# A change to a kernel

A Trainium2 kernel in raw Bass. Each change is traced through the code before it is run; then its result is given, and at the end why.

## The inputs

From the reference program:

~~~python
kernel_name = 'mk_gnn_resnorm_d4_gnn_r64_e3e996'
~~~

The reference program's inputs, by name, type and shape:

~~~text
x: float32 [100000, 16]
src: int32 [50000]
dst: int32 [50000]
edge_attr_16: float32 [50000, 16]
edge_type_8: int32 [50000]
L0_gnn_W_msg: float32 [16, 256]
L0_gnn_b_msg: float32 [256]
L0_gnn_W_attn: float32 [16, 256]
L0_gnn_b_attn: float32 [256]
L1_gnn_W_tp: float32 [16, 16, 16]
L1_gnn_weight: float32 [16, 16]
L1_gnn_bias: float32 [16]
L2_gnn_eps1: float32 []
L2_gnn_w1a: float32 [16, 16]
L2_gnn_b1a: float32 [16]
L2_gnn_w1b: float32 [16, 16]
L2_gnn_b1b: float32 [16]
L2_gnn_eps2: float32 []
L2_gnn_w2a: float32 [16, 16]
L2_gnn_b2a: float32 [16]
L2_gnn_w2b: float32 [16, 16]
L2_gnn_b2b: float32 [16]
L3_gnn_edge_emb: float32 [8, 256]
L3_gnn_w_ih: float32 [48, 16]
L3_gnn_w_hh: float32 [48, 16]
L3_gnn_b_ih: float32 [48]
L3_gnn_b_hh: float32 [48]
~~~

## The kernel

This version passes the check below. Parts that the changes do not touch are left out, as marked.

~~~python
from contextlib import ExitStack
import concourse.bass as bass
from concourse import mybir
FP32 = mybir.dt.float32
BF16 = mybir.dt.bfloat16
I32 = mybir.dt.int32
FP16 = mybir.dt.float16
ALU = mybir.AluOpType
ACT = mybir.ActivationFunctionType
AX = mybir.AxisListType.X
P = 128
F = 16
N_NODES = 100000
N_EDGES = 50000
TYPES = 8
SLOTS = 56
NODE_TILE = P * SLOTS
NODE_TILES = -(-N_NODES // NODE_TILE)
NP = NODE_TILES * NODE_TILE
PACK = P // F
PACKS = SLOTS // PACK
W = SLOTS * F
ET = 512
TILES = -(-N_EDGES // ET)
EP = TILES * ET
SUB = ET // P
# ... lines 27 to 34 left out
SG = 8
# ... lines 36 to 41 left out
LOOP_FROM, LOOP_TO, DEPTH = 6, TILES - 4, 5
# ... lines 43 to 56 left out
def build_program(nc, x, ef, wlog, repcon, src_t, dst_t, next_t, src_row, dst_row, prev_row, type_row, first_row,
                  const, par, par16, block_node, out):
    assert EP % G == 0 and GROUPS % 2 == 0 and TILES % 2 == 0 and NODE_TILES % 2 == 0
    ctx = ExitStack()
    with ctx:
        def sb(name, shape, dt=FP32):
            return ctx.enter_context(nc.sbuf_tensor(name, shape, dt))
# ... lines 64 to 120 left out
        xidx = sb("xidx", [P, 2 * SUB], I32)
        fidx = [sb(f"fidx{b}", [P, SUB], I32) for b in range(2)]
        xg = sb("xg", [P, 2 * SUB, F])
        xq = sb("xq", [P, 2 * SUB, PARTS, F])
# ... lines 125 to 128 left out
        hS, ww, lnd, inv = halves[0:4]
        e1, rat = halves[4:6], halves[6:8]
        LONG = CH * (ET + 1)
        longs = [arena[:, 8 * UNIT + k * LONG:8 * UNIT + (k + 1) * LONG] for k in range(9)]
        uu, dd, den, num = (longs[2 * k:2 * k + 2] for k in range(4))
        qq = longs[8]
        by_half = lambda t: t.rearrange("p (h e) -> p h e", h=CH)
        body = lambda t: by_half(t)[:, :, 1:ET + 1]
        lead = lambda t: by_half(t)[:, :, 0:1]
        final = lambda t: by_half(t)[:, :, ET:ET + 1]
        at_mx = (N_UNITS - 2) * UNIT
        mx = [arena[:, at_mx + b * (UNIT + 2):at_mx + (b + 1) * (UNIT + 2)].rearrange("p (h e) -> p h e", h=CH)
              for b in range(2)]
        fts = [sb(f"fts{b}", [P, SUB * F]) for b in range(2)]
        kcol = [sb(f"kcol{b}", [P, GJ], I32) for b in range(2)]
        kcf = [sb(f"kcf{b}", [P, GJ]) for b in range(2)]
        cnt = [sb(f"cnt{b}", [P, GJ]) for b in range(2)]
        kdf = sb("kdf", [P, GJ])
        kmd = sb("kmd", [P, GJ])
        sidx = [sb(f"sidx{b}", [P, GJ], I32) for b in range(2)]
        y_last = [sb(f"y_last{b}", [P, P]) for b in range(2)]
        cmb = [sb(f"cmb{b}", [P, GJ, F]) for b in range(2)]
        xin = [sb(f"xin{b}", [P, W]) for b in range(2)]
        ain = [sb(f"ain{b}", [P, W]) for b in range(2)]
        yout = [sb(f"yout{b}", [P, W]) for b in range(2)]
        vv = sb("vv", [P, W])
        xm = sb("xm", [P, W])
        st = sb("st", [P, 6, SLOTS])
        eps_col = sb("eps_col", [P, 1])
        wbk = [sb(f"wb{k}", [P, 4 * F * F]) for k in range(2)]
        bd = [sb(f"bd{k}", [P, P]) for k in range(4)]
        bdg = [sb(f"bdg{k}", [P, 4 * P]) for k in range(2)]
        bgate = sb("bgate", [P, 4, F])
        flat = lambda t: t.rearrange("p a b -> p (a b)")
        tile_of = lambda k: spare[k][:, 0:W]
        krow = [t[:, 0:G].bitcast(I32) for t in ain]
        eqm = [t[:, 0:G] for t in yout]
        y_sum = extra[:, 0:COLS * F]
        red = [extra[:, COLS * F + b * SG * F:COLS * F + (b + 1) * SG * F] for b in range(2)]
        turned_oneh, xblk = ([spare[2 * k + b] for b in range(2)] for k in range(2))
        masked = spare[4]
        rel_row = [spare[5 + b][:, 0:UNIT // 2].bitcast(BF16) for b in range(2)]
# ... lines 171 to 177 stand in the diff
        sq_first = extra[:, 7 * UNIT:7 * UNIT + W]
        rin = [edge_in[:, b * 2 * ET:b * 2 * ET + W] for b in range(2)]
        zz, yy, yT, hT, ex, zc = (tile_of(k) for k in range(3, 9))
        gate_set = [extra[:, 0:4 * UNIT], arena[:, (N_ACC + 1) * UNIT:(N_ACC + 5) * UNIT]]
        gates = [[t[:, a * UNIT:a * UNIT + W] for a in range(4)] for t in gate_set]
        rh, nn, zx = (tile_of(k) for k in (14, 11, 12))
        m_turned, x_turned = [tile_of(13), hT], [yT, rin[0]]
        sT = [spare[4][:, 0:P], spare[4][:, P:2 * P]]
        prod = [spare[5][:, 0:512], spare[5][:, 512:1024]]
        raw, pool_prod = ([spare[a][:, 0:512], spare[a][:, 512:1024], spare[8][:, 512 * k:512 * (k + 1)]]
                          for k, a in enumerate((6, 7)))
# ... lines 189 to 194 stand in the diff
        k_same, k_far, k_m, k_idx = (sem(n) for n in ("k_same", "k_far", "k_m", "k_idx"))
        tables_out, next_in = sem("tables_out"), sem("next_in")
        w_tp, w_made, w_bias = sem("w_tp"), sem("w_made"), sem("w_bias")
        main_in = pair("main_in")
        fidx_made, xidx_made, x_gathered = sem("fidx_made"), sem("xidx_made"), sem("x_gathered")
        xT_ps, xT_sb, h_ps, h_sb, wa_ps, wm_ps = (sem(n) for n in ("xT_ps", "xT_sb", "h_ps", "h_sb", "wa_ps", "wm_ps"))
        e2_done, m_first, m_done, e1_done, w_done, r_done, p_first, q_first = (
            sem(n) for n in ("e2_done", "m_first", "m_done", "e1_done", "w_done", "r_done", "p_first", "q_first"))
        p_done, c_done, q_done, den_done, num_done, ln_done, inv_done, rat_done = (
            sem(n) for n in ("p_done", "c_done", "q_done", "den_done", "num_done", "ln_done", "inv_done", "rat_done"))
        x_cast, split_done, casts = sem("x_cast"), sem("split_done"), sem("casts")
        ft_ps, ft_sb = sem("ft_ps"), sem("ft_sb")
        ft_scattered = pair("ft_scattered")
        sum_in, rel_in, added = pair("sum_in"), pair("rel_in"), [sem(f"added{k}") for k in range(TABLES)]
        y_zero, blk_done, turned_done, expand_ps, masked_done, red_done, y_done_all = (
            sem(n) for n in ("y_zero", "blk_done", "turned_done", "expand_ps", "masked_done", "red_done", "y_done_all"))
        first_in, row_made, counted, v_shift, v_ones, v_n, v_t, v_b, v_idx = (
            sem(n) for n in ("first_in", "row_made", "counted", "v_shift", "v_ones", "v_n", "v_t", "v_b", "v_idx"))
        v_rows, v_rel, v_cast, v_turned, v_off, slots_done, offs_in, src_in, type_in = (
            sem(n) for n in ("v_rows", "v_rel", "v_cast", "v_turned", "v_off", "slots_done", "offs_in",
                             "src_in", "type_in"))
        d_gathered = [sem(f"d_gathered{q}") for q in range(QUEUE)]
        picked, tiles_ready, io_done, mask_done, y_copied = (
            sem(n) for n in ("picked", "tiles_ready", "io_done", "mask_done", "y_copied"))
        oneh_done, placed_done, slot_ps, acc_done = (
            sem(n) for n in ("oneh_done", "placed_done", "slot_ps", "acc_done"))
        kcf_done, eq_done, kdf_done, kmd_done, sidx_done, comb_ps, comb_sb = (
            sem(n) for n in ("kcf_done", "eq_done", "kdf_done", "kmd_done", "sidx_done", "comb_ps", "comb_sb"))
        tmask_done, zt_done, ztT_ps, ztT_sb, ym_ps, msg_done = (
            sem(n) for n in ("tmask_done", "zt_done", "ztT_ps", "ztT_sb", "ym_ps", "msg_done"))
        ACC_ZEROS = 1
        POOL_FROM = TILE_GROUPS + 1
        TYPES_DONE = TILE_GROUPS + TILE_GROUPS % 2
        def slot_sums(k, n):
            if k < DST_PASSES - 1:
                return ps[0] if n % 2 else ps[2]
            return ps[0] if n > TYPES_DONE and n % 2 else ps[2]
        node_in, late_in, stored = pair("node_in"), pair("late_in"), pair("stored")
        v_done, s_own, s_xm, s_sq, s_ln, s_sd, y_done = (
            sem(n) for n in ("v_done", "s_own", "s_xm", "s_sq", "s_ln", "s_sd", "y_done"))
        b_tps, b_tsb, b_ps, b_pool, b_z, b_zb = (
            sem(n) for n in ("b_tps", "b_tsb", "b_ps", "b_pool", "b_z", "b_zb"))
# ... lines 237 to 239 left out
        l_max, l_zc, l_ex, l_se, l_ln, l_t = (sem(n) for n in ("l_max", "l_zc", "l_ex", "l_se", "l_ln", "l_t"))
        u_tps, u_tsb, u_ps, u_g, u_sig, u_rh, u_in, u_n, u_zx, u_zd = (
            sem(n) for n in ("u_tps", "u_tsb", "u_ps", "u_g", "u_sig", "u_rh", "u_in", "u_n", "u_zx", "u_zd"))
# ... lines 243 to 252 left out
        def tiles_for(n):
            return min(-(-SG * (n + 1) // PACKS), NODE_TILES)
# ... lines 255 to 270 left out
        NODE_HALF = NODE_TILES // 2
        def node_steps(eng, step, peeled=1):
            step(0, 0)
            step(0, 1)
            with eng.Fori(1, NODE_HALF - peeled) as i:
                step(i, 0)
                step(i, 1)
            for k in range(NODE_HALF - peeled, NODE_HALF):
                step(k, 0)
                step(k, 1)
        def softmax_steps(eng, step):
            steps(eng, step, 0, LOOP_FROM, LOOP_TO, TILES + DEPTH)
# ... lines 283 to 286 left out
        def rows(table, i, c):
            return table[ntile(2 * i + c), :].rearrange("(g p j) f -> p g (j f)", g=PACKS, p=P)
        def tiled(buf):
            return buf.rearrange("p (g q) -> p g q", g=PACKS)
# ... lines 291 to 307 left out
        node_loads = [[(xin, x), (ain, ft_t)], [(xin, sums[0]), (ain, sums[1]), (rin, sums[2])], [(xin, x2_t)],
                      [(xin, h_t)], [(ain, x3_t)]]
        late_loads = {3: (ain, x2_t), 4: (xin, x3_t)}
        node_store = [None, x2_t, h_t, x3_t, out]
        loads_before = [sum(len(n) for n in node_loads[:k]) * NODE_HALF for k in range(NODE_PHASES + 1)]
        def node_count(ph, i, c):
            return NODE_TILES * ph + 2 * i + c
# ... lines 315 to 318 left out
        def wait_late(eng, ph, i, c):
            eng.wait_ge(late_in[c], 16 * i + 16 * (NODE_HALF * (ph - 3) + 1))
        def wait_loaded(eng, ph, i, c):
            eng.wait_ge(node_in[c % 2], 16 * loads_before[ph] + 16 * len(node_loads[ph]) * (nth(i, c) + 1))
        @block.sync
        def _(sp):
            def wait(sem_, value):
                sp.wait_ge(sem_, value)
                if not static(value):
                    sp.nop(nofuse=True)
# ... lines 329 to 340 left out
            for q in range(SQ):
                sp.dma_start(growt[0:TILES, q * P:(q + 1) * P].bitcast(I32),
                             type_row.rearrange("(q t e) -> q t e", q=SQ, e=P)[q]).then_inc(type_in, 16)
            wait(zero_made, 2)
            wait(k_far, 1)
            sp.dma_start(far_row[0:EP].rearrange("(p c) -> p c", p=P), kt).then_inc(tables_out, 16)
            sp.dma_start(far_row[EP:EP + 1].rearrange("(a n) -> a n", a=1), zero[0:1, 0:1]).then_inc(tables_out, 16)
            wait(row_made, 1)
            sp.dma_start(slot_rows, sl_row[:, :]).then_inc(tables_out, 16)
            wait(tables_out, 48)
            sp.dma_start(offs[:, :], slot_rows.rearrange("(b a) p -> b (a p)", b=1)).then_inc(offs_in, 16)
            wait(v_cast, 4)
            sp.dma_start(rel_t.rearrange("(q p) e -> p q e", p=P), rel_b.rearrange("p (q e) -> p q e", q=SQ)
                         ).then_inc(tables_out, 16)
            def load_step(i, c):
                if inside(i, c, TILES):
                    b = c % 2
                    if later(i, c, 2):
                        wait(wm_ps, 2 * i + c - 1)
                        wait(m_done, 2 * i + c - 1)
# ... lines 361 to 363 left out
                if static(i):
                    for t in range(3 * c, min(3 * c + 3, NODE_TILES)):
                        sp.dma_start(rows(ft_t, 0, t), tiled(zero[:, :])).then_inc(ft_zero, 16)
                if not static(i) and c == 0:
                    for k in range(TABLES):
                        sp.dma_start(sums[k][bass.ds((i - LOOP_FROM // 2) * CLEAR_ROWS, CLEAR_ROWS), :]
                                     .rearrange("(p k) f -> p (k f)", p=P), zero[:, 0:CLEAR_SLOTS * F]
                                     ).then_inc(sums_zero, 16)
            softmax_steps(sp, load_step)
            def node_stage(ph):
                def load_one(i, c, buf, table, done):
                    sp.dma_start(tiled(buf[c][:, :]), rows(table, i, c)).then_inc(done[c], 16)
                def load(i, c):
                    for buf, table in node_loads[ph]:
                        load_one(i, c, buf, table, node_in)
                def load_late(i, c):
                    if ph in late_loads:
                        load_one(i, c, *late_loads[ph], late_in)
                def free(i, c):
                    if ph == 4:
                        wait(u_tps, 2 * i + c + 1)
                    else:
                        wait(g_y, NODE_TILES * (ph - 2) + 2 * i + c + 1)
                def step(i, c):
                    d = (c + 1) % 2
                    i1 = i + (c + 1) // 2
                    if ph >= 2 and inside(i, c + 3, NODE_TILES):
                        free(i1, d)
                        load(i1 + 1, d)
                    wait(y_done, node_count(ph, i, c) + 1)
                    if ph:
                        sp.dma_start(rows(node_store[ph], i, c), tiled(yout[c][:, :])).then_inc(stored[c], 16)
                    if inside(i, c + 2, NODE_TILES):
                        if ph < 2:
                            load(i + 1, c)
                        load_late(i + 1, c)
                for c in range(2):
                    load(0, c)
                    load_late(0, c)
                if ph >= 2:
                    sum_by_destination(ph - 2)
                    free(0, 0)
                    load(1, 0)
                node_steps(sp, step, peeled=2)
                for c in range(2):
# ... lines 409 to 418 stand in the diff
                        return
                    b = c % 2
                    if later(i, c, 2):
                        wait(sidx_done, 2 * i + c - 1)
                    cols = bass.ds((2 * i + c) * GJ, GJ)
                    sp.dma_start(kcol[b][:, :], key_t[:, cols]).then_inc(sum_in[b], 16)
                    sp.dma_start(krow[b], key_row[bass.ds((2 * i + c) * G, G)].rearrange("(a n) -> a n", a=1)
                                 .broadcast_to((P, G))).then_inc(sum_in[b], 16)
                def load_rel(i, c):
                    if not inside(i, c, SLOT_GROUPS):
                        return
                    if later(i, c, 2):
                        wait(turned_done, 2 * i + c - 1)
                    sp.dma_start(rel_row[c % 2], rel_t[bass.ds((2 * i + c) * SG, SG), :]
                                 .rearrange("(a s) e -> a (s e)", a=1).broadcast_to((P, SG * P))
                                 ).then_inc(rel_in[c % 2], 16)
# ... lines 435 to 444 stand in the diff
                    load_nodes(t + 2)
                    if t == 0:
                        load_rel(0, 2)
                        issued = 3
                    for n in first_tile_with(1, t):
                        load_rel(0, n + 3)
                        issued = n + 4
                    if t >= NODE_TILES - 2:
                        load_keys(0, t - NODE_TILES + 2)
                for n in range(issued, AHEAD + 2):
                    load_rel(0, n)
                expand_steps(sp, step)
            def sum_by_destination(k):
                for g in range(TILE_GROUPS):
# ... lines 459 to 466 stand in the diff
            node_stage(1)
            for k in range(DST_PASSES):
                node_stage(k + 2)
        @block.gpsimd
        def _(pool):
            pool.iota(kspare, pattern=[[P, COLS]], base=NP, channel_multiplier=1).then_inc(counted, 1)
            pool.iota(vcnt, pattern=[[1, COLS]], base=0, channel_multiplier=0).then_inc(counted, 1)
            pool.iota(sl_i[:, :], pattern=[[P, SQ]], base=0, channel_multiplier=1).then_inc(counted, 1)
            def row_gathers():
                pool.wait_ge(v_idx, 1)
                for q in range(SQ):
                    pool.indirect_dma_start(grow[:, q * P:(q + 1) * P].bitcast(I32), None,
                                            dst_row.rearrange("(t e) -> t e", e=P),
                                            bass.IndirectOffsetOnAxis(ap=sl_ti[:, q:q + 1], axis=0)
                                            ).then_inc(v_rows, 16)
            def step(i, c):
                if inside(i, c - 5, TILES):
                    b = (c - 5) % 2
                    if not later(i, c - 5, 1):
                        pool.wait_ge(ft_zero, 16 * NODE_TILES)
                    pool.wait_ge(ft_sb, 2 * i + c - 5 + 1)
                    pool.wait_ge(fidx_made, 2 * i + c - 5 + 1)
                    pool.nop(nofuse=True)
                    for k in range(SUB):
                        pool.indirect_dma_start(ft_t, bass.IndirectOffsetOnAxis(ap=fidx[b][:, k:k + 1], axis=0),
                                                fts[b][:, k * F:(k + 1) * F], None).then_inc(ft_scattered[b], 16)
                if c % 2:
                    gather(i, c + 3)
            def gather(i, c):
                if not inside(i, c, TILES):
                    return
                pool.wait_ge(xidx_made, nth(i, c) + 1)
                if later(i, c, 2):
                    pool.wait_ge(split_done, 2 * nth(i, c) - 1)
                pool.nop(nofuse=True)
                for k in range(2 * SUB):
                    pool.indirect_dma_start(xg[:, k, :], None, x,
                                            bass.IndirectOffsetOnAxis(ap=xidx[:, k:k + 1], axis=0)
                                            ).then_inc(x_gathered, 16)
            gather(0, 0)
            row_gathers()
            gather(0, 2)
# ... lines 509 to 511 left out
            def first_adds(n):
# ... lines 513 to 517 left out
                for j in range(SG):
                    if n or j:
                        pool.wait_ge(y_done_all, SG * n + j)
                    o = y_sum[:, bass.ds(at[j], F)]
                    pool.tensor_tensor(o, o, red[n % 2][:, j * F:(j + 1) * F], ALU.add).then_inc(y_done_all, 1)
            def sum_by_source():
                pool.wait_ge(picked, 2)
                pool.wait_ge(y_zero, 2)
                for n in range(AHEAD):
                    first_adds(n)
                pool.wait_ge(sums_zero, 16 * CLEARS * TABLES)
                sent = [0] * TABLES
                for n in range(GROUPS):
                    pool.wait_ge(comb_sb, n + 1)
                    pool.wait_ge(sidx_done, n + 1)
                    for j in range(GJ):
                        k = table_of(n, j)
                        if sent[k]:
                            pool.wait_ge(added[k], 16 * sent[k])
                        sent[k] += 1
                        pool.indirect_dma_start(sums[k],
                                                bass.IndirectOffsetOnAxis(ap=sidx[n % 2][:, j:j + 1], axis=0),
                                                cmb[n % 2][:, j, :], None, compute_op=ALU.add).then_inc(added[k], 16)
            def sum_by_destination(k, table):
                for b in range(2):
                    pool.wait_ge(stored[b], 16 * NODE_HALF * (k + 1))
                for g in range(TILE_GROUPS):
                    n = TILE_GROUPS * k + g
                    if n >= QUEUE:
                        pool.wait_ge(tiles_ready, n - QUEUE + 1)
                    for j in range(SG):
                        t = g * SG + j
                        pool.indirect_dma_start(dy[:, t, :], None, table,
                                                bass.IndirectOffsetOnAxis(ap=srci[:, t:t + 1], axis=0)
                                                ).then_inc(d_gathered[n % QUEUE], 16)
            def bilinear(i, c):
                for g in range(PACKS):
                    n = pack_count(i, c, g)
                    for k in range(1, 4):
                        pool.wait_ge(b_read[k], n + 1)
                        if has_packs_before(i, c, g):
                            pool.wait_ge(b_z, 4 * (n - 1) + k + 1)
                        multiply(pool, pool_prod[k - 1], raw[k - 1], x1_of(i, c), g, k).then_inc(b_pool, 1)
            sum_by_source()
            node_steps(pool, bilinear)
            for k, table in enumerate((x2_t, h_t, x3_t)):
                sum_by_destination(k, table)
            last_pass = SLOT_GROUPS * (DST_PASSES - 1)
            pool.wait_ge(placed_done, last_pass + POOL_FROM)
            for n in range(POOL_FROM, SLOT_GROUPS):
                b = n % 2
                pool.wait_ge(slot_ps, 2 * (last_pass + n - 1))
                pool.wait_ge(y_copied, last_pass + n + 1)
                pool.tensor_tensor(
                    placed[b].rearrange("p (s j f) -> p s j f", s=SG, f=F),
                    jmask[:, n * SG * PACK:(n + 1) * SG * PACK].rearrange("p (s j) -> p s j", s=SG)
# ... lines 574 to 579 stand in the diff
                b = c % 2
                n = 2 * i + c
                if inside(i, c, TILES):
                    if later(i, c, 1):
                        act.wait_ge(m_done, n)
                        act.activation(mx[b][:, :, 0:1], mx[1 - b][:, :, ET:ET + 1], ACT.Copy).then_inc(m_first, 1)
                    act.wait_ge(h_ps, n + 1)
                    if later(i, c, 1):
                        act.wait_ge(e1_done, n)
                    act.activation(flat(hS), ps[2][:, :], ACT.Copy).then_inc(h_sb, 1)
                if inside(i, c - 1, TILES) and later(i, c - 1, 1):
                    act.wait_ge(den_done, n - 1)
                    act.activation(lead(uu[1 - b]), final(den[b]), ACT.Copy).then_inc(p_first, 1)
                    act.wait_ge(num_done, n - 1)
                    act.activation(lead(qq), final(num[b]), ACT.Copy).then_inc(q_first, 1)
                if inside(i, c - 4, TILES):
                    act.wait_ge(ft_ps, 2 * i + c - 4 + 1)
                    if later(i, c - 4, 2):
                        act.wait_ge(ft_scattered[b], 16 * SUB * nth(i, c - 4))
                    act.activation(fts[b][:, :], ps[3][:, 512:512 + SUB * F], ACT.Copy).then_inc(ft_sb, 1)
                    act.activation(fidx[b][:, :], ko[:, bass.ds((2 * i + c - 4) * SUB, SUB)],
                                   ACT.Copy).then_inc(fidx_made, 1)
                if c % 2 == 0:
                    copy_xidx(i, c + 4)
                if inside(i, c - 2, TILES):
                    act.wait_ge(den_done, 2 * i + c - 2 + 1)
                    if later(i, c - 2, 1):
                        act.wait_ge(inv_done, 2 * i + c - 2)
                    act.activation(lnd[:, :, :], body(den[b]), ACT.Ln).then_inc(ln_done, 1)
                    act.wait_ge(ln_done, 2 * i + c - 2 + 1)
                    if later(i, c - 2, 1):
                        act.wait_ge(rat_done, 2 * i + c - 2)
                    act.activation(inv[:, :, :], lnd[:, :, :], ACT.Exp, scale=-1.0).then_inc(inv_done, 1)
                copy_xT(i, c + 1)
                if c % 2 == 0:
                    cast_x(i, c + 2)
                if inside(i, c, TILES):
                    act.wait_ge(w_done, n + 1)
                    if later(i, c, 2):
                        act.wait_ge(num_done, n - 1)
                    act.activation(body(uu[b]), ww[:, :, :], ACT.Relu, scale=-1.0).then_inc(r_done, 1)
                    act.activation(body(dd[b]), ww[:, :, :], ACT.Relu).then_inc(r_done, 1)
# ... lines 622 to 625 left out
            def cast_x(i, c):
                if not inside(i, c, TILES):
                    return
                act.wait_ge(x_gathered, 32 * SUB * (nth(i, c) + 1))
# ... lines 630 to 632 left out
            def copy_xidx(i, c):
                if not inside(i, c, TILES):
                    return
                if later(i, c, 2):
                    act.wait_ge(x_gathered, 32 * SUB * nth(i, c))
                act.activation(xidx[:, :], srci[:, bass.ds((2 * i + c) * SUB, 2 * SUB)], ACT.Copy).then_inc(xidx_made, 1)
            def copy_xT(i, c):
                if not inside(i, c, TILES):
# ... lines 641 to 653 left out
            def norm(ph, i, c, between=None):
                n = node_count(ph, i, c)
                act.wait_ge(s_xm, n + 1)
# ... lines 657 to 665 left out
            def sum_by_source():
# ... lines 667 to 698 left out
                for t in range(NODE_TILES):
# ... lines 700 to 706 left out
                act.wait_ge(y_done, NODE_TILES)
# ... lines 708 to 710 left out
            def sum_by_destination(k):
# ... lines 712 to 714 left out
                if k:
                    act.wait_ge(g_hsb, NODE_TILES * k)
                act.activation(io_p, io_8[:, :], ACT.Copy).then_inc(io_done, 1)
                act.wait_ge(y_done, node_count(k + 2, 0, 0))
                for t in range(NODE_TILES):
                    act.activation(acc[:, t * W:(t + 1) * W], zero[:, :], ACT.Copy)
                act.activation(acc[:, NODE_TILES * W:(BLOCKS + 1) * P], zero[:, 0:(BLOCKS + 1) * P - NODE_TILES * W],
# ... lines 722 to 770 left out
            def copy_turned(i, c, g):
                if not inside(i, c, NODE_TILES):
# ... lines 773 to 779 left out
            def bilinear_pack(i, c, g):
                if not inside(i, c, NODE_TILES):
# ... lines 782 to 797 left out
            node_steps(act, bilinear)
            sum_by_destination(0)
            def gin_turned(q, i, c):
                if not inside(i, c, NODE_TILES):
                    return
                act.wait_ge(g_tps, NODE_TILES * q + 2 * i + c + 1)
                act.activation(yT, ps[0][:, 0:W], ACT.Copy).then_inc(g_tsb, 1)
            def gin_hidden(q, i, c):
                if not inside(i, c, NODE_TILES):
                    return
                n = NODE_TILES * q + 2 * i + c
# ... lines 809 to 815 left out
            node_steps(act, gin)
# ... lines 817 to 828 left out
            node_steps(act, gin_out)
            sum_by_destination(2)
            def gru(i, c):
                n = 2 * i + c
                act.wait_ge(u_g, PACKS * (n + 1))
                act.activation(gates[c][0], gates[c][0], ACT.Sigmoid).then_inc(u_sig, 1)
                act.activation(gates[c][1], gates[c][1], ACT.Sigmoid).then_inc(u_sig, 1)
                act.wait_ge(u_in, n + 1)
                act.activation(nn, gates[c][2], ACT.Tanh).then_inc(u_n, 1)
                gru_turned(i, c + 2)
                norm(4 - 1, i, c)
            def gru_turned(i, c):
                if not inside(i, c, NODE_TILES):
# ... lines 842 to 850 left out
            node_steps(act, gru)
        @block.tensor
        def _(pe):
# ... lines 854 to 861 left out
            def turn_slots():
                pe.wait_ge(v_cast, 3)
                pe.wait_ge(row_made, 1)
                for q in range(SQ):
                    pe.transpose(ps[1][:, q * P:(q + 1) * P], relp_s[:, q * P:(q + 1) * P], ident)
                    pe.transpose(ps[1][:, 512 + q * P:512 + (q + 1) * P], relj_s[:, q * P:(q + 1) * P], ident)
                    last = pe.transpose(ps[3][:, 512 + q * TILES:512 + (q + 1) * TILES],
                                        type_s[0:TILES, q * P:(q + 1) * P], ident[0:TILES, 0:TILES])
                last.then_inc(v_turned, 1)
            def step(i, c):
                b = c % 2
                n = 2 * i + c
                if inside(i, c - 4, TILES):
# ... lines 875 to 877 left out
                    for k in range(SUB):
# ... lines 879 to 882 left out
                if inside(i, c, TILES):
# ... lines 884 to 891 left out
                    for k, used, made in ((0, w_done, wa_ps), (1, e1_done, wm_ps)):
                        if later(i, c, 1):
                            pe.wait_ge(used, n)
                        elif k == 0:
                            pe.wait_ge(w_made, TYPES)
# ... lines 897 to 904 left out
            def transpose(i, c):
                if not inside(i, c, TILES):
# ... lines 907 to 911 left out
                for k in range(SUB):
                    last = pe.matmul(ps[3][0:PARTS * F, k * P:(k + 1) * P],
                                     high(xq[:, c % 2 * SUB + k, :, :].rearrange("p a f -> p (a f)")), identb[:, :],
# ... lines 915 to 999 left out
            def turn(i, c, g):
                if not inside(i, c, NODE_TILES):
# ... lines 1002 to 1008 left out
                for table in (xin, ain, rin):
                    last = pe.matmul(ps[0][:, 512 * par_:512 * par_ + P], table[c % 2][:, g * P:(g + 1) * P], ident,
                                     start=table is xin, stop=table is rin)
# ... lines 1012 to 1027 left out
            node_steps(pe, bilinear)
            sum_by_destination(0)
            def gin(q, i, c):
                n = NODE_TILES * q + 2 * i + c
# ... lines 1032 to 1045 left out
            node_steps(pe, lambda i, c: gin(0, i, c))
            sum_by_destination(1)
            node_steps(pe, lambda i, c: gin(1, i, c))
            sum_by_destination(2)
            def turn_gates(n):
                if n >= NODE_TILES:
# ... lines 1052 to 1060 left out
            def gru(i, c):
                n = 2 * i + c
                turn_gates(n + 1)
                pe.wait_ge(u_tsb, 2 * (n + 1))
                for g in range(PACKS):
                    bank = ps[2 + g // 2 % 2][:, 512 * (g % 2):512 * (g % 2 + 1)]
                    if g >= 4:
                        pe.wait_ge(u_g, PACKS * n + g - 3)
                    elif later(i, c, 1):
                        pe.wait_ge(u_g, PACKS * n + min(g - 2, 0))
                    pe.matmul(bank, m_turned[c % 2][:, g * P:(g + 1) * P], bdg[0][:, :], start=True, stop=False)
                    pe.matmul(bank, x_turned[c % 2][:, g * P:(g + 1) * P], bdg[1][:, :], start=False, stop=True).then_inc(u_ps, 1)
            wait_sums(pe, 2)
            turn_gates(0)
            for n in range(NODE_TILES):
                gru(0, n)
        @block.vector
        def _(dve):
            def split(i, c):
                if not inside(i, c, TILES):
# ... lines 1081 to 1093 left out
            dve.tensor_scalar(kt, kd, -1.0, -FAR, ALU.add, ALU.mult).then_inc(k_far, 1)
# ... lines 1095 to 1099 left out
            dve.tensor_tensor(vsum, vrow, vcnt, ALU.add).then_inc(v_shift, 1)
# ... lines 1101 to 1106 left out
            dve.tensor_scalar(sl_t[:, :], sl_n[:, :], -1.0, 0.0, ALU.add, ALU.max).then_inc(v_t, 1)
# ... lines 1108 to 1118 left out
            dve.tensor_scalar(sl_tab[:, 2 * SQ:3 * SQ], sl_gi[:, :], 1.0, None, ALU.add).then_inc(v_off, 1)
# ... lines 1120 to 1125 left out
            dve.tensor_tensor(ko, kt2, kdst, ALU.add).then_inc(k_idx, 1)
# ... lines 1127 to 1131 left out
            dve.tensor_copy(type_s[0:TILES, :], growt[0:TILES, :].bitcast(I32)).then_inc(v_cast, 1)
# ... lines 1133 to 1154 left out
            dve.tensor_tensor(flatg[:, 0:32], prm[:, A_BIH:A_BIH + 32], prm[:, A_BHH:A_BHH + 32],
                              ALU.add).then_inc(w_bias, 1)
            dve.tensor_copy(flatg[:, 32:48], prm[:, A_BIH + 32:A_BIH + 48]).then_inc(w_bias, 1)
            dve.tensor_copy(flatg[:, 48:64], prm[:, A_BHH + 32:A_BHH + 48]).then_inc(w_bias, 1)
            dve.tensor_scalar(prm[:, A_EPS1:A_EPS1 + 2], prm[:, A_EPS1:A_EPS1 + 2], 1.0, None,
                              ALU.add).then_inc(w_bias, 1)
# ... lines 1161 to 1193 left out
            def step(i, c):
# ... lines 1195 to 1199 left out
                if inside(i, c, TILES):
# ... lines 1201 to 1207 left out
                    for h in range(CH):
                        last = dve.tensor_tensor_scan(mx[b][:, h, 1:ET + 1], ps[0][:, h * ET:(h + 1) * ET], far[b][:, :],
                                                      mx[b][:, h, 0:1], ALU.max, ALU.add)
# ... lines 1211 to 1214 left out
                    dve.tensor_tensor(ww[:, :, :], e2p, mx[b][:, :, 0:ET], ALU.subtract).then_inc(w_done, 1)
                    dve.wait_ge(wm_ps, n + 1)
                    dve.tensor_tensor(flat(e1[b]), ps[1][:, :], flat(hS), ALU.mult).then_inc(e1_done, 1)
                if inside(i, c - 1, TILES):
# ... lines 1219 to 1227 left out
                    dve.tensor_tensor_scan(den[o], dd[o], uu[o], 0.0, ALU.mult, ALU.add).then_inc(den_done, 1)
# ... lines 1229 to 1231 left out
                    dve.tensor_tensor_scan(num[o], dd[o], qq, 0.0, ALU.mult, ALU.add).then_inc(num_done, 1)
                if inside(i, c - 2, TILES):
# ... lines 1234 to 1249 left out
            def norm(ph, n_norm, i, c, v, between=()):
                n = NODE_TILES * n_norm + 2 * i + c
                dve.wait_ge(v_done, n + 1)
                dve.tensor_reduce(st[:, 0, :], slots(v), AX, ALU.add).then_inc(s_own, 1)
                dve.wait_ge(s_own, 2 * n + 1)
                dve.scalar_tensor_tensor(slots(xm[:, :]), over(st[:, 0, :]), -1.0 / F, slots(v),
                                         ALU.mult, ALU.add).then_inc(s_xm, 1)
# ... lines 1257 to 1259 left out
                dve.tensor_reduce(st[:, 1, :], slots(sq[:, :] if ph else sq_first), AX, ALU.add).then_inc(s_own, 1)
# ... lines 1261 to 1268 left out
            def sum_by_source():
# ... lines 1270 to 1291 left out
                def expand_sum(i, c):
# ... lines 1293 to 1297 left out
                    dve.tensor_reduce(red[b].rearrange("p (s f) -> p s f", s=SG),
                                      masked.rearrange("p (s f j) -> p s f j", s=SG, f=F), AX, ALU.add
                                      ).then_inc(red_done, 1)
                def expand(i, c):
# ... lines 1302 to 1314 left out
                    for j in range(SG):
                        dve.wait_ge(y_done_all, SG * n + j)
                        o = y_sum[:, bass.ds(at[j], F)]
                        dve.tensor_tensor(o, o, red[b][:, j * F:(j + 1) * F], ALU.add).then_inc(y_done_all, 1)
                def keys(i, c):
# ... lines 1320 to 1343 left out
                    dve.tensor_tensor(sidx[b][:, :], kmd[:, :], kcf[b][:, :], ALU.add).then_inc(sidx_done, 1)
# ... lines 1345 to 1351 left out
                for t in range(NODE_TILES):
                    wait_loaded(dve, 0, t // 2, t % 2)
                    dve.tensor_tensor(vv[:, :], xin[t % 2][:, :], ain[t % 2][:, :], ALU.add).then_inc(v_done, 1)
                    ready = first_tile_with(1, t)
                    if ready:
                        norm(0, 0, t // 2, t % 2, vv[:, :],
                             [lambda n=ready[0]: expand_mask(0, n), lambda n=ready[0]: expand_sum(0, n)])
                        expanded = ready[0] + 1
                    else:
                        norm(0, 0, t // 2, t % 2, vv[:, :])
# ... lines 1362 to 1365 left out
            def sum_by_destination(k):
                base = SLOT_GROUPS * k
                typed = k == DST_PASSES - 1
                iota = cst[:, C_IOTA:C_IOTA + TYPES].unsqueeze(1)
                by_slot = lambda t: t.rearrange("p (s q) -> p s q", s=SG)
                dve.wait_ge(io_done, k + 1)
                def place_types(g):
# ... lines 1373 to 1377 left out
                    dve.tensor_tensor(tmask[b][:, :, :], iota.broadcast_to((P, SG, TYPES)),
                                      typ[:, g * SG:(g + 1) * SG].unsqueeze(2).broadcast_to((P, SG, TYPES)),
# ... lines 1380 to 1382 left out
                    dve.tensor_tensor(zt[b].rearrange("p (t k f) -> p t k f", t=SG, f=F),
                                      tmask[b][:, :, :].unsqueeze(3).broadcast_to((P, SG, TYPES, F)),
                                      dy[:, g * SG:(g + 1) * SG, :].unsqueeze(2).broadcast_to((P, SG, TYPES, F)),
# ... lines 1386 to 1405 left out
                def collect(i, c):
# ... lines 1407 to 1410 left out
                    for j in range(SG):
# ... lines 1412 to 1415 left out
                        dve.tensor_tensor(o, o, slot_sums(k, c)[:, j * P:(j + 1) * P], ALU.add).then_inc(acc_done, 1)
# ... lines 1417 to 1436 left out
            dve.tensor_tensor(jmask.rearrange("p (s j) -> p s j", j=PACK),
                              cst[:, C_IOTA:C_IOTA + TYPES].unsqueeze(1).broadcast_to((P, slot_count, PACK)),
# ... lines 1439 to 1441 left out
            def first_pair(i, c, g):
                if not inside(i, c, NODE_TILES):
# ... lines 1444 to 1449 left out
            def bilinear_pack(i, c, g):
                if not inside(i, c, NODE_TILES):
# ... lines 1452 to 1454 left out
                for k in range(PACK // 2):
# ... lines 1456 to 1460 left out
                    dve.tensor_reduce(slots(zz)[:, s0:s0 + 2, :],
                                      ([prod[n_par(c, g)]] + pool_prod)[k].rearrange("p (s w u) -> p s w u", s=2, u=F),
                                      AX, ALU.add).then_inc(b_z, 1)
            def bilinear(i, c):
# ... lines 1465 to 1468 left out
                dve.tensor_tensor(slots(zz), slots(zz),
                                  prm[:, A_BTP:A_BTP + F].unsqueeze(1).broadcast_to((P, SLOTS, F)),
                                  ALU.add).then_inc(b_zb, 1)
                dve.wait_ge(b_zb, m + 1)
                dve.tensor_tensor(vv[:, :], zz, x1_of(i, c), ALU.add).then_inc(v_done, 1)
                norm(1, 1, i, c, vv[:, :], [lambda g=g: bilinear_pack(i, c + 1, g) for g in range(2)])
# ... lines 1475 to 1477 left out
            node_steps(dve, bilinear)
            sum_by_destination(0)
            def gin_ahead(q, ph, i, c):
                if not inside(i, c, NODE_TILES):
                    return
                n = NODE_TILES * q + 2 * i + c
# ... lines 1484 to 1486 left out
                dve.scalar_tensor_tensor(yy, xin[c % 2][:, :], prm[:, A_EPS1 + q:A_EPS1 + q + 1], acc_of(i, c),
                                         ALU.mult, ALU.add).then_inc(g_y, 1)
            def gin(q, ph, i, c, dst):
                n = NODE_TILES * q + 2 * i + c
# ... lines 1491 to 1493 left out
                dve.tensor_tensor(slots(dst), slots(ps[2][:, 0:W]),
                                  prm[:, a:a + F].unsqueeze(1).broadcast_to((P, SLOTS, F)),
                                  ALU.add).then_inc(g_o, 1)
                dve.wait_ge(g_o, n + 1)
            def gin_first(i, c):
                gin_ahead(0, 2, i, c + 1)
                gin(0, 2, i, c, zz)
                wait_yout(2, i, c)
                dve.tensor_scalar(yout[c][:, :], zz, 0.0, None, ALU.max).then_inc(y_done, 1)
            wait_sums(dve, 0)
            gin_ahead(0, 2, 0, 0)
            node_steps(dve, gin_first)
            sum_by_destination(1)
            def gin_second(i, c):
                gin(1, 3, i, c, zz)
                n = 2 * i + c
                dve.tensor_reduce(st[:, 4, :], slots(zz), AX, ALU.max).then_inc(l_max, 1)
                dve.wait_ge(l_max, n + 1)
                dve.tensor_tensor(slots(zc), slots(zz), over(st[:, 4, :]), ALU.subtract).then_inc(l_zc, 1)
                gin_ahead(1, 3, i, c + 1)
                dve.wait_ge(l_ex, n + 1)
                dve.tensor_reduce(st[:, 4, :], slots(ex), AX, ALU.add).then_inc(l_se, 1)
                dve.wait_ge(l_zc, n + 1)
                wait_late(dve, 3, i, c)
                dve.tensor_tensor(vv[:, :], zc, ain[c][:, :], ALU.add).then_inc(l_t, 1)
                dve.wait_ge(l_ln, n + 1)
                dve.wait_ge(l_t, n + 1)
                dve.tensor_tensor(slots(vv[:, :]), slots(vv[:, :]), over(st[:, 5, :]),
                                  ALU.subtract).then_inc(v_done, 1)
                norm(3, 2, i, c, vv[:, :])
            wait_sums(dve, 1)
            gin_ahead(1, 3, 0, 0)
            node_steps(dve, gin_second)
            sum_by_destination(2)
            def gru(i, c):
                n = 2 * i + c
                gates_ahead(i, c + 1, range(PACKS // 2 + 1))
                dve.wait_ge(u_sig, 2 * (n + 1))
                dve.wait_ge(u_g, PACKS * (n + 1))
                dve.tensor_tensor(rh, gates[c][0], gates[c][3], ALU.mult).then_inc(u_rh, 1)
                dve.wait_ge(u_rh, n + 1)
                dve.tensor_tensor(gates[c][2], rh, gates[c][2], ALU.add).then_inc(u_in, 1)
                gates_ahead(i, c + 1, range(PACKS // 2 + 1, PACKS))
                dve.wait_ge(u_n, n + 1)
                wait_late(dve, 4, i, c)
# ... lines 1539 to 1545 stand in the diff
                norm(4, 3, i, c, vv[:, :])
            def gates_ahead(i, c, packs):
                if not inside(i, c, NODE_TILES):
                    return
                n = 2 * i + c
                wait_loaded(dve, 4, i, c)
                for g in packs:
                    bank = ps[2 + g // 2 % 2][:, 512 * (g % 2):512 * (g % 2 + 1)].rearrange("p (a j f) -> p a j f", a=4, f=F)
                    gate_cols = gate_set[c % 2].rearrange("p (a k) -> p a k", a=4)[:, :, g * P:(g + 1) * P]
                    dve.wait_ge(u_ps, PACKS * n + g + 1)
                    dve.tensor_tensor(gate_cols.rearrange("p a (j f) -> p a j f", f=F), bank,
                                      bgate[:, :, :].unsqueeze(2).broadcast_to((P, 4, PACK, F)),
                                      ALU.add).then_inc(u_g, 1)
            gates_ahead(0, 0, range(PACKS))
            node_steps(dve, gru)
def kernel(**inputs):
    import numpy as np
    import concourse.bacc as bacc
    from concourse.bass_utils import run_bass_kernel_spmd
    a = {k: np.asarray(v) for k, v in inputs.items()}
    def padded(v, n, fill):
        return np.concatenate([v, np.full((n - len(v),) + v.shape[1:], fill, v.dtype)])
    def edge_tiles(v):
        return np.ascontiguousarray(v.reshape(COLS, P).T)
    tiled = lambda w: np.tile(w, (PACK, 1))
    on_all = lambda v: np.tile(v.reshape(1, -1), (P, 1))
    src, dst = padded(a["src"], EP, N_NODES), padded(a["dst"], EP, N_NODES)
    none = np.full((1,), NP, dst.dtype)
    p = np.arange(P)
    const = np.zeros((P, C_N), np.float32)
    const[:, C_ID:C_ID + P] = np.eye(P)
    const[:, C_TRI:C_TRI + G] = np.arange(G)[None] - (G - P) <= p[:, None]
    const[:, C_BLK:C_BLK + PACK] = p[:, None] // F == np.arange(PACK)[None]
    const[:, C_TRASH:C_TRASH + GJ] = NP + np.arange(GJ)[None] * P + p[:, None]
    const[:, C_IOTA:C_IOTA + TYPES] = np.arange(TYPES)[None]
    const[:, C_SELO:C_SELO + F] = p[:, None] % F == np.arange(F)[None]
    block_node = np.tile((PACK * p[None, :] + np.arange(PACK, dtype=np.float32)[:, None]).reshape(1, -1), (P, 1))
    rep = np.zeros((F, CH, P), np.float32)
    for h in range(CH):
        rep[PACK * h + p // F, h, p] = 1.0
    par = np.concatenate([
        on_all(a["L1_gnn_bias"]), on_all(a["L2_gnn_b1b"]), on_all(a["L2_gnn_b2b"]),
        on_all(a["L3_gnn_b_ih"]), on_all(a["L3_gnn_b_hh"]),
# ... lines 1589 to 1592 left out
        a["L3_gnn_edge_emb"].reshape(TYPES, F, F).transpose(0, 2, 1).reshape(P, F),
# ... lines 1594 to 1616 left out
~~~

## The check

Each version is built for the chip and then run in the instruction-level simulator with its race detector on. The run must end, and the outputs must be finite and agree with the reference within bounds. A version can fail by a data race, a semaphore race, a deadlock, NaN or inf, wrong values, a read of memory that it has not written, or a refusal by the build. The simulator fills memory that was never written with NaN and refuses most reads of bytes that still belong to an earlier tile.

## Change 1, to the kernel above

~~~diff
--- before.py
+++ after.py
@@ -171,7 +171,6 @@
         dy = extra[:, 0:COLS * F].rearrange("p (t f) -> p t f", f=F)
         jmask = sb("jmask", [P, SLOT_GROUPS * SG * PACK], BF16)
         io_8 = sb("io_8", [P, P])
-        tmask = [sb(f"tmask{b}", [P, SG, TYPES]) for b in range(2)]
         oneh, placed, zt = ([spare[2 * k + b] for b in range(2)] for k in range(3))
         ztT = [spare[6], extra[:, COLS * F:COLS * F + UNIT]]
         sq = tile_of(0)
@@ -189,6 +188,8 @@
         ps = [ctx.enter_context(nc.psum_tensor(f"ps{k}", [P, 1024], FP32)) for k in range(4)]
         ysl = [ps[3][:, 512 * b:512 * b + P] for b in range(2)]
         msg, io_p = ps[1][:, 0:P], ps[1][:, 512:512 + P]
+        at_mask = [512 + P + b * SG * TYPES for b in range(2)]
+        tmask = [ps[1][:, a:a + SG * TYPES].rearrange("p (s k) -> p s k", s=SG) for a in at_mask]
         block = ctx.enter_context(nc.Block())
         cst_in, keys_in, zero_made, first_made = (sem(n) for n in ("cst_in", "keys_in", "zero_made", "first_made"))
         ft_zero, sums_zero = sem("ft_zero"), sem("sums_zero")
@@ -409,10 +410,10 @@
                     if ph:
                         wait(stored[c], 16 * NODE_HALF * ph)
             def first_norm_and_sum_by_source(key_t, key_row):
-                def load_nodes(t):
+                def load_nodes(t, loads=node_loads[0]):
                     if t >= NODE_TILES:
                         return
-                    for buf, table in node_loads[0]:
+                    for buf, table in loads:
                         sp.dma_start(tiled(buf[t % 2][:, :]), rows(table, 0, t)).then_inc(node_in[t % 2], 16)
                 def load_keys(i, c):
                     if not inside(i, c, GROUPS):
@@ -435,10 +436,15 @@
                 def step(i, c):
                     load_rel(i, c + AHEAD + 2)
                     load_keys(i, c + 2)
-                load_nodes(0)
-                load_nodes(1)
+                wait(w_done, TILES)
                 load_rel(0, 0)
                 load_rel(0, 1)
+                load_nodes(0, node_loads[0][:1])
+                load_nodes(1, node_loads[0][:1])
+                for b in range(2):
+                    wait(ft_scattered[b], 16 * SUB * TILES // 2)
+                load_nodes(0, node_loads[0][1:])
+                load_nodes(1, node_loads[0][1:])
                 issued = 2
                 for t in range(NODE_TILES):
                     wait(y_done, t + 1)
@@ -459,8 +465,6 @@
                     n = TILE_GROUPS * k + g
                     wait(d_gathered[n % QUEUE], 16 * SG * (n // QUEUE + 1))
                     sp.nop(nofuse=True).then_inc(tiles_ready, 1)
-            for b in range(2):
-                wait(ft_scattered[b], 16 * SUB * TILES // 2)
             first_norm_and_sum_by_source(src_t, src_row)
             for k in range(TABLES):
                 wait(added[k], 16 * landed(k, 0, GROUPS))
@@ -574,6 +578,13 @@
                     .unsqueeze(3).broadcast_to((P, SG, PACK, F)),
                     y_last[b].rearrange("p (s f) -> p s f", s=SG).unsqueeze(2).broadcast_to((P, SG, PACK, F)),
                     ALU.mult).then_inc(placed_done, 1)
+            def gru(i, c):
+                n = 2 * i + c
+                pool.wait_ge(u_n, n + 1)
+                wait_late(pool, 4, i, c)
+                pool.wait_ge(s_xm, NODE_TILES * 3 + n)
+                pool.tensor_tensor(vv[:, :], nn, xin[c][:, :], ALU.add).then_inc(l_t, 1)
+            node_steps(pool, gru)
         @block.scalar
         def _(act):
             def step(i, c):
@@ -1539,7 +1550,6 @@
                 dve.tensor_tensor(zx, xin[c][:, :], nn, ALU.subtract).then_inc(u_zx, 1)
                 dve.wait_ge(u_zx, n + 1)
                 dve.tensor_tensor(rh, zx, gates[c][1], ALU.mult).then_inc(u_zd, 1)
-                dve.tensor_tensor(vv[:, :], nn, xin[c][:, :], ALU.add).then_inc(l_t, 1)
                 dve.wait_ge(u_zd, n + 1)
                 dve.wait_ge(l_t, NODE_TILES + n + 1)
                 dve.tensor_tensor(vv[:, :], vv[:, :], rh, ALU.add).then_inc(v_done, 1)
~~~

### Trace

1. Diff, hunk by hunk.
 - `tmask` leaves SBUF.
 - `tmask[b]` becomes a view of `ps[1]`: columns 640..703 and 704..767, in the bank that also holds `io_p`.
 - `load_nodes` gains a `loads` argument.
 - Sync now waits `w_done` at TILES, issues `load_rel` 0 and 1, loads `x` into `xin`, waits `ft_scattered`, then loads `ft_t` into `ain`. The outer `ft_scattered` wait goes.
 - Pool gains a `gru` loop that writes `vv` and increments `l_t`.
 - DVE loses that add.

2. Size and legality of the PSUM masks. SG*TYPES = 64, so the views span 640..767 of 1024 fp32 columns. `io_p` ends at 639 and nothing overlaps. `ps[1]` is two 2 KiB banks, and both masks lie in the second. The mask write takes `iota` and `typ`, both SBUF, and its output is fp32, a 4-byte dtype, which the Trainium skill's PSUM page requires of a VectorE write. The `zt` product reads one PSUM tensor (`tmask`) and one SBUF tensor (`dy`), within the page's limit of one PSUM tensor input. `ps` is created two lines before the views. These bytes need no `has_written` care, since DVE alone writes and reads them here.

3. Does another engine touch that bank meanwhile? The PSUM page counts any two engines in one bank and quadrant as a collision. ACT writes `io_p` there and increments `io_done`; DVE starts each pass with `dve.wait_ge(io_done, k + 1)`, before `place_types`. `msg` is `ps[1][:, 0:P]`, the other bank. `ysl` is in `ps[3]`. `slot_sums` in the last pass gives `ps[2]` up to TYPES_DONE, which leaves `ps[0]`, two banks, for the 1024 columns of turned `zt`. The PE lines that name the latter are left out. Pool reads `jmask`, never `tmask`. After the pass PE goes through `wait_sums(pe, 2)` before `turn_gates(0)`. The printed lines show no foreign access.

4. What does `rel_row` overlay when loaded early? `rel_row[b]` is the first 512 fp32 columns of `spare[5+b]`; the definition of `spare` is left out. The numbers: EP = 98*512 = 50176, COLS = 392, NODE_TILES = 14, and `acc` is 99*128 = 12672 columns if BLOCKS is 98, hence 13 units of 1024. `gate_set[1]` is arena units 14..17. `longs` end at 8192 + 9*1026 = 17426, in unit 17. If `spare[0]` is unit 13, `spare[5]` and `spare[6]` are units 18 and 19, the place of `mx` at N_UNITS - 2 when N_UNITS is 20. The GRU uses agree: `spare[7..14]` would be the eight units of `extra`, with `gates[0]` in units 0..3 and `nn`, `zx`, `m_turned[0]`, `rh` in 4, 5, 6, 7.

5. Is `w_done` at TILES enough for `mx`? The last tile is 97. ACT copies `mx[0]`'s last column before `m_first`, DVE scans into `mx[1]`, and then `dve.tensor_tensor(ww, e2p, mx[b][:, :, 0:ET], ...)` increments `w_done` to 98. That is the last printed reader. The tail of the pipeline (`uu`, `dd`, `den`, `num`, `lnd`, `inv`, `rat`) lives in units 0..17, away from 18 and 19. The early DMA overwrites only dead bytes under this layout.

6. Source of `load_rel`. `rel_t` is written by the DMA that brings `tables_out` to 64. The DMA page says two DMAs on a queue are not ordered, so some wait must cover it. The printed lines contain only `wait(tables_out, 48)`, and the 64 wait is in an omitted line. If it precedes the edge loop on DVE or Sync, `w_done` covers it; if it sat only on the scatter path the order could now be missing. This is a residual doubt, not a finding.

7. `xin`, `ain` and counts. `x` is an input and `xin` is its own tensor. Tile 0 gives `node_in[0]` 16 for `x` and 16 for `ft_t`; `wait_loaded(dve, 0, 0, 0)` asks 32, both landed. Tile 1 does the same on `node_in[1]`. At t = 0 `load_nodes(2)` uses the default, both loads, reaching 64, and tile 2 asks 64. `ft_t` reads stay behind both `ft_scattered` waits at 16*4*49 = 3136. `krow`, which aliases `ain`, is loaded only after `y_done` near t = 12. `ft_scattered` thus still precedes everything that needs it.

8. Pool GRU, operands. `nn` and `xin[c]` are SBUF and so is `vv`, so GpSimd's lack of PSUM does not matter. `wait_late` is an outer helper. `u_n` at n+1 orders the tanh. `wait_late(pool, 4, i, c)` at i = 0 asks 16*8 = 128 on `late_in[c]`: seven loads in phase 3 plus one. At i = 6 it asks 224, all fourteen.

9. Does Pool overwrite `vv` while DVE still reads it? `norm(4, 3, ...)` reads `vv` in the `s_own` reduction and in the `s_xm` operation. DVE waits for the former before issuing the latter. For n = 0 Pool waits `s_xm` 42, the end of norm index 2; for n = 7 it waits 49, the xm of tile 6; for n = 13 it waits 55. Each value says the preceding tile's last printed `vv` reader has completed. The DVE write `vv + rh` of that tile is earlier still, through `v_done`.

10. Are `nn` and `xin` reused too soon? ACT writes the next `nn` after `u_in` at n+2, which DVE issues in the next trip, after `wait_ge(l_t, NODE_TILES + n + 1)`. Pool's read is therefore finished. Sync refills `xin[c]` by `load_late` after `y_done` of the tile, which follows `v_done` and hence `l_t`. Both close through DVE's wait.

11. `l_t` now has two incrementers. DVE makes 14 in `gin_second`, waiting for each. Pool's first comes after `s_xm` 42, which follows them. DVE waits 15, 22 at n = 7 and 28 at n = 13, values only Pool can complete. Cycle check: Pool n needs ACT's tanh n and DVE's xm n-1; neither needs Pool n. Pool reaches its loop after the last `placed` work, whose results are needed earlier. DVE's remaining neighbours, `u_zx` then `u_zd`, keep their waits.

12. Weighing. No fault is established. The riskiest new access is the early `rel_row` DMA over `mx`, closed by `wait(w_done, TILES)`, with hidden `tables_out` and `spare` lines as the remaining doubt. Pool's `vv` write is closed by the `s_xm` wait, and the PSUM masks by `io_done`. The forecast is a pass, and a data race would be the likeliest failure otherwise.

Verdict before the run: it passes the check (chance of passing: 83 in 100).

### Result

The version passed the check.

## Why change 1 passed

A near version deadlocked:

~~~text
DeadlockException: Deadlock detected!
simulate(): machine quiescent with 6 timeline(s) still parked — deadlock:
  Core 0: PL waits for ACT, ACT waits for PL.
  The program has branches, so an instruction said to be still to come may never run.
  Core 0: PL is stuck at I-8414 (EventSemaphore, just before kernel.py:574): u_n (Sem250) is 0 and must be >= 1. ACT I-15890 (Activation, kernel.py:848) would add 1, but comes 185 instructions after I-30613, where ACT is stuck; 5 more instructions would add to it.
[cut]
~~~

From that version to this one:

~~~diff
--- before.py
+++ after.py
@@ -567,11 +567,4 @@
             for k, table in enumerate((x2_t, h_t, x3_t)):
                 sum_by_destination(k, table)
-            def gru(i, c):
-                n = 2 * i + c
-                pool.wait_ge(u_n, n + 1)
-                wait_late(pool, 4, i, c)
-                pool.wait_ge(s_xm, NODE_TILES * 3 + n)
-                pool.tensor_tensor(vv[:, :], nn, xin[c][:, :], ALU.add).then_inc(l_t, 1)
-            node_steps(pool, gru)
             last_pass = SLOT_GROUPS * (DST_PASSES - 1)
             pool.wait_ge(placed_done, last_pass + POOL_FROM)
@@ -586,4 +579,11 @@
                     y_last[b].rearrange("p (s f) -> p s f", s=SG).unsqueeze(2).broadcast_to((P, SG, PACK, F)),
                     ALU.mult).then_inc(placed_done, 1)
+            def gru(i, c):
+                n = 2 * i + c
+                pool.wait_ge(u_n, n + 1)
+                wait_late(pool, 4, i, c)
+                pool.wait_ge(s_xm, NODE_TILES * 3 + n)
+                pool.tensor_tensor(vv[:, :], nn, xin[c][:, :], ALU.add).then_inc(l_t, 1)
+            node_steps(pool, gru)
         @block.scalar
         def _(act):
~~~

The easiest place to break is the order of work on the Pool queue. The new `gru` loop opens with `pool.wait_ge(u_n, n + 1)`. ACT increments `u_n` only in its own `gru`, which it reaches after `sum_by_destination(2)`. The last destination pass in turn needs Pool's `placed` work for `range(POOL_FROM, SLOT_GROUPS)`. In this version `node_steps(pool, gru)` stands after that loop, so the pass can finish and ACT can reach the tanh.

The near version differs only in putting the same block before `pool.wait_ge(placed_done, last_pass + POOL_FROM)`. Its message has Pool stuck with `u_n` at 0, needing 1. The ACT instruction that would add 1 comes 185 instructions after I-30613, where ACT is stuck, and ACT waits for PL. The text naming the semaphore on which ACT waits is cut; it likely stands for the missing `placed` work, the only Pool work that the near version puts behind the new loop. The rule comes from the code and the message: a wait must not precede, on its own queue, work that its producer needs.

The moved add itself is held by `pool.wait_ge(s_xm, NODE_TILES * 3 + n)` before `vv` is overwritten, and by DVE's `dve.wait_ge(l_t, NODE_TILES + n + 1)` before `vv` is used.

The trace in hindsight. The forecast was right. Step 11 decided it: "Pool reaches its loop after the last `placed` work" is exactly what the near version reverses. Steps 9 and 10 close the `vv`, `nn` and `xin` reuse, and their counts 42, 49, 55 recount correctly.

One slip: step 2 says `ps` is created "two lines before the views"; two lines (`ysl`, `msg`) stand between it and `at_mask`, and `tmask` follows that. The order it relied on is right.

Steps 4 and 5 rested on an inferred layout of `spare`, `arena` and `BLOCKS`; step 6 on a left-out wait for `tables_out`; step 3 partly on left-out PE lines. The pass settles these doubts for the simulator only; a chip run is not run.

To carry over. When work that waits on a late phase is moved to another engine's in-order queue, check that it stands after every piece of work on that queue which the producer of the awaited semaphore still needs, directly or through other engines.
